# A change to a kernel

A Trainium2 kernel in raw Bass. Each change is traced through the code before it is run; then its result is given, and at the end why.

## The inputs

The reference program's inputs, by name, type and shape:

~~~text
L0_attn_hidden_states: float32 [4, 256, 512]
L0_attn_q_a_w: float32 [512, 192]
L0_attn_q_a_norm_w: float32 [192]
L0_attn_q_b_w: float32 [192, 6144]
L0_attn_kv_a_w: float32 [512, 128]
L0_attn_kv_a_norm_w: float32 [64]
L0_attn_kv_b_w: float32 [64, 8192]
L0_attn_o_w: float32 [4096, 512]
L0_attn_idx_wq_w: float32 [512, 2048]
L0_attn_idx_wk_w: float32 [512, 128]
L0_attn_idx_weights_w: float32 [512, 16]
L0_ffn_lora_A: float32 [8, 16, 512]
L0_ffn_lora_B: float32 [8, 512, 16]
L0_ffn_W: float32 [512, 512]
L0_ffn_bias: float32 [512]
L0_ffn_lora_weights: float32 [8]
L1_attn_freqs_cos: float32 [1, 64]
L1_attn_freqs_sin: float32 [1, 64]
L1_attn_wq: float32 [4096, 512]
L1_attn_wk: float32 [1024, 512]
L1_attn_wv: float32 [1024, 512]
L1_attn_wo: float32 [512, 4096]
L1_attn_k_cache: float32 [128, 32, 8, 128]
L1_attn_v_cache: float32 [128, 32, 8, 128]
L1_attn_block_idx: int32 [16]
L1_ffn_w1: float32 [1376, 512]
L1_ffn_w2: float32 [1376, 512]
L1_ffn_w3: float32 [512, 1376]
~~~

## The kernel

This version passes the check below. Parts that the changes do not touch are left out, as marked.

~~~python
from contextlib import ExitStack
import numpy as np
import concourse.bass as bass
from concourse import mybir
F32 = mybir.dt.float32
F32R = mybir.dt.float32r
BF16 = mybir.dt.bfloat16
I32 = mybir.dt.int32
ALU = mybir.AluOpType
ACT = mybir.ActivationFunctionType
AX_X = mybir.AxisListType.X
P = 128
D = 512
KT = D // P
B, S = 4, 256
T = B * S
# ... lines 17 to 21 left out
IDX_H, IDX_D, TOPK = 16, 128, 128
SCALE0 = float(NOPE + ROPE) ** -0.5
THETA = 10000.0
PROJ = Q_RANK + KV_RANK + ROPE + IDX_D + IDX_H
G0 = 4
NG0 = H0 // G0
# ... lines 28 to 30 left out
NKV, HD, REP = 8, 128, 4
BLOCK, NBLK, NSEL = 32, 128, 16
CT = NSEL * BLOCK // P
NKT = CT + S // P
NKEY = NKT * P
SCALE1 = float(HD) ** -0.5
WG = REP * HD + 2 * HD
FH = 1376
FC = (FH + P - 1) // P
FHP = FC * P
QB = 64
NF4 = np.array([-1.0, -0.6961928009986877, -0.5250730514526367, -0.39491748809814453, -0.28444138169288635,
                -0.18477343022823334, -0.09105003625154495, 0.0, 0.07958029955625534, 0.16093020141124725,
                0.24611230194568634, 0.33791524171829224, 0.44070982933044434, 0.5626170039176941,
                0.7229568362236023, 1.0], np.float32)
# ... lines 46 to 53 stand in the diff
def passes(pe, out, pairs, start=True, stop=True):
    n = len(pairs)
    for i, (w, x) in enumerate(pairs):
        last = pe.matmul(out, w, x, start=start and i == 0, stop=stop and i == n - 1)
    return last
def three(wh, wl, xh, xl):
    return [(wh, xh), (wh, xl), (wl, xh)]
def f32(ap):
    return ap.bitcast(F32)
class Norm:
    def __init__(self, c, ctx, name):
        self.c = c
        nc = c.nc
        sem = lambda n: c.sem(f"{name}_{n}")
        self.stats_done, self.stats_chain = sem("stats_done"), sem("stats_chain")
        self.var_ready, self.std_ready, self.rstd_chain = sem("var_ready"), sem("std_ready"), sem("rstd_chain")
        self.z_ready, self.z_turned = sem("z_ready"), sem("z_turned")
        self.hi_done, self.lo_done = sem("hi_done"), sem("lo_done")
        sb = lambda n, s, d=F32: ctx.enter_context(nc.sbuf_tensor(f"{name}_{n}", s, d))
        self.stats, self.mv = sb("stats", [P, TT, 6]), sb("mv", [P, TT, 2])
        self.tmp = sb("tmp", [P, 5, TT])
        self.z = sb("z", [P, 2, D])
    def vector(self, dve, after=lambda t: None):
# ... lines 77 to 99 left out
        cols = slice(t * P, (t + 1) * P)
# ... lines 101 to 119 left out
def newton(nc, dve, chain, v, std, r0, a, rstd):
# ... lines 121 to 127 left out
    dve.wait_ge(chain, 4)
    nc.vector.tensor_tensor(rstd, r0, a, ALU.mult).then_inc(chain, 1)
    dve.wait_ge(chain, 5)
def setup(c):
    nc = c.nc
    with ExitStack() as ctx:
# ... lines 134 to 140 stand in the diff
            def _(sp):
                sp.dma_start(la[:, :], c.ins["lora_a"]).then_inc(loaded, 16)
                sp.dma_start(lb[:, :], c.ins["lora_b"]).then_inc(loaded, 16)
                sp.dma_start(lw[:, :], c.ins["lora_w"].unsqueeze(1).broadcast_to([LORA_N, LORA_R]).unsqueeze(2)
# ... lines 145 to 153 stand in the diff
                pool.wait_ge(ident_made, 1)
                nc.gpsimd.affine_select(out=c.ident[:, :], in_=c.ident[:, :], compare_op=ALU.not_equal, fill=1.0,
                                        base=0, pattern=[[-1, P]], channel_multiplier=1).then_inc(ident_made, 1)
                nc.gpsimd.memset(c.zero_bf[:, :], 0.0).then_inc(ident_made, 1)
                pool.wait_ge(ident_made, 2)
                nc.gpsimd.tensor_copy(c.ident_bf[:, :], c.ident[:, :]).then_inc(ident_made, 1)
            @block.vector
            def _(dve):
                dve.wait_ge(loaded, 64)
                nc.vector.tensor_scalar(lb[:, :], lb[:, :], lw[:, 0:1], float(ALPHA) / LORA_R, ALU.mult, ALU.mult
                                        ).then_inc(scaled, 1)
# ... lines 165 to 267 stand in the diff
        sb = lambda n, s, d=F32: ctx.enter_context(nc.sbuf_tensor(n, s, d))
        rows, w3c, out = sb("tw_rows", [P, 2, D]), sb("tw_w3", [P, KT, P]), sb("tw_out", [P, 3, D])
        loaded, turned, copied, stored = c.sem("tw_loaded"), c.sem("tw_turned"), c.sem("tw_copied"), c.sem("tw_stored")
        with nc.Block() as block:
            @block.sync
# ... lines 273 to 282 stand in the diff
                                 out[:, :, :].rearrange("p m n -> p (m n)")).then_inc(stored, 16)
                sp.sem_inc(stored, 16)
                load(0)
                with sp.Fori(0, FC - 1) as i:
                    load(i + 1)
                    keep(i)
                keep(FC - 1)
                sp.wait_ge(stored, 16 * FC + 16)
            @block.tensor
# ... lines 292 to 298 stand in the diff
                            src = rows[:, m, k * P:(k + 1) * P] if m < 2 else w3c[:, k, :]
                            last = pe.transpose(c.bank(m)[:, k * P:(k + 1) * P], src, c.ident[:, :])
                    last.then_inc(turned, 1)
            @block.scalar
            def _(act):
                with act.Fori(0, FC) as i:
                    act.wait_ge(turned, i + 2)
                    act.wait_ge(stored, i * 16 + 16)
                    nc.scalar.activation(out[:, 0, :], c.bank(0), ACT.Copy).then_inc(copied, 1)
                    nc.scalar.activation(out[:, 1, :], c.bank(1), ACT.Copy).then_inc(copied, 1)
            @block.vector
            def _(dve):
# ... lines 311 to 328 stand in the diff
                    pe.wait_ge(norm.lo_done, t + 1)
                    if t >= 4:
                        pe.wait_ge(added, t - 3)
# ... lines 332 to 346 stand in the diff
            @block.vector
            def _(dve):
                def add(t):
                    dve.wait_ge(product, t + 1)
                    dve.wait_ge(biased, t + 1)
                    nc.vector.scalar_tensor_tensor(c.X[:, t, :], c.bank(2 + t % 4), 0.5, c.X[:, t, :],
# ... lines 353 to 359 stand in the diff
                norm.vector(dve, after)
                add(TT - 2)
                add(TT - 1)
def ffn1(c, name):
    nc = c.nc
    HALF = T // 2
    with ExitStack() as ctx:
        norm = Norm(c, ctx, name)
        sb = lambda n, s, d=F32: ctx.enter_context(nc.sbuf_tensor(f"{name}_{n}", s, d))
        raw = sb("raw", [P, 2, 3, D])
        wh, wl = sb("wh", [P, 2, 3, D], F32R), sb("wl", [P, 2, 3, D], F32R)
        act_g, h = sb("silu", [P, 2, D]), sb("h", [P, 2, D])
        hh, hl = sb("hh", [P, 2, D], F32R), sb("hl", [P, 2, D], F32R)
        sem = lambda n: c.sem(f"{name}_{n}")
# ... lines 374 to 376 left out
        h_done, h_hi, h_lo, down, summed, added = (sem("h"), sem("h_hi"), sem("h_lo"), sem("down"), sem("summed"),
                                                   sem("added"))
# ... lines 379 to 402 left out
            def _(sp):
                def load(n, par, half):
                    src = c.wd[bass.ds(n - half * FC, 1), :, :].rearrange("o p (m n) -> (o p) m n", m=3)
                    sp.wait_ge(in_lo, n + 1)
                    sp.dma_start(raw[:, par, 0:2, :], src[:, 0:2, :]).then_inc(in_loaded[par], 16)
                    sp.wait_ge(out_lo, n + 1)
                    sp.dma_start(raw[:, par, 2, :], src[:, 2, :]).then_inc(out_loaded[par], 16)
                for half in range(2):
                    chunks(sp, lambda n, par, nth: load(n, par, half), half)
# ... lines 412 to 514 left out
def latents(c):
    nc = c.nc
    with ExitStack() as ctx:
        norm = Norm(c, ctx, "lt_norm")
        sb = lambda n, s, d=F32: ctx.enter_context(nc.sbuf_tensor(f"lt_{n}", s, d))
        sem = lambda n: c.sem(f"lt_{n}")
        w = sb("w", [P, KT, PROJ])
        wh, wl = sb("wh", [P, KT, PROJ], F32R), sb("wl", [P, KT, PROJ], F32R)
# ... lines 523 to 525 left out
        w_loaded, w_hi, w_lo, tables = sem("w_loaded"), sem("w_hi"), sem("w_lo"), sem("tables")
        projected, copied, squared, ms_ready, rms_ready, chain = (sem("projected"), sem("copied"), sem("squared"),
                                                                  sem("ms"), sem("rms"), sem("chain"))
        turned_part, u_ready, u_turned, u_hi, u_lo = sem("part"), sem("u"), sem("u_turned"), sem("u_hi"), sem("u_lo")
        v_base, v_hi, iw_done = sem("v"), sem("v_hi"), sem("iw")
        KV0, KP0, IK0, IW0 = Q_RANK, Q_RANK + KV_RANK, Q_RANK + KV_RANK + ROPE, PROJ - IDX_H
        with nc.Block() as block:
# ... lines 533 to 544 left out
            def _(sp):
                sp.dma_start(w[:, :, :], c.ins["proj"].rearrange("(k p) n -> p k n", p=P)).then_inc(w_loaded, 16)
                sp.dma_start(qw[:, :], c.ins["q_norm"].partition_broadcast(P)).then_inc(tables, 16)
                sp.dma_start(kw[:, :], c.ins["kv_norm"].partition_broadcast(P)).then_inc(tables, 16)
                sp.dma_start(cos[:, :, :], c.ins["key_cos"].rearrange("(h p) n -> p h n", p=P)).then_inc(tables, 16)
                sp.dma_start(sin[:, :, :], c.ins["key_sin"].rearrange("(h p) n -> p h n", p=P)).then_inc(tables, 16)
            @block.gpsimd
            def _(pool):
                pool.wait_ge(w_hi, 1)
                nc.gpsimd.tensor_tensor(wl[:, :, :], w[:, :, :], f32(wh[:, :, :]), ALU.subtract).then_inc(w_lo, 1)
            @block.tensor
            def _(pe):
                def project(t):
# ... lines 558 to 560 left out
                    pairs = []
# ... lines 562 to 565 left out
                for t in range(TT):
                    norm.turn(pe, t)
                    if t == 1:
                        pe.wait_ge(w_lo, 1)
                    if t:
                        project(t - 1)
                project(TT - 1)
# ... lines 573 to 579 stand in the diff
                    last.then_inc(u_turned, 1)
            @block.scalar
            def _(act):
                act.wait_ge(w_loaded, 16)
                nc.scalar.activation(wh[:, :, :], w[:, :, :], ACT.Copy).then_inc(w_hi, 1)
# ... lines 585 to 590 left out
                act.wait_ge(ms_ready, 1)
# ... lines 592 to 600 stand in the diff
            def _(dve):
# ... lines 602 to 611 left out
                newton(nc, dve, chain, ms, rms, r0, a, rinv)
                dve.wait_ge(copied, TT)
                dve.wait_ge(tables, 64)
                nc.vector.tensor_scalar(c.IW[:, :, :], pj[:, :, IW0:PROJ], float(IDX_H) ** -0.5, float(IDX_D) ** -0.5,
# ... lines 616 to 625 stand in the diff
                    if t >= 2:
# ... lines 627 to 652 left out
def indexer(c):
    nc = c.nc
    with ExitStack() as ctx:
        sb = lambda n, s, d=F32: ctx.enter_context(nc.sbuf_tensor(f"ix_{n}", s, d))
        sem = lambda n: c.sem(f"ix_{n}")
        raw = sb("raw", [P, 2, KT, IDX_D])
        wh, wl = sb("wh", [P, 2, KT, IDX_D], F32R), sb("wl", [P, 2, KT, IDX_D], F32R)
# ... lines 660 to 663 left out
        loaded = [sem("loaded0"), sem("loaded1")]
        w_hi, w_lo, q_done, q_hi, q_lo = ( sem("w_hi"), sem("w_lo"), sem("q"), sem("q_hi"),
                                                  sem("q_lo"))
        scored, relued, summed = sem("scored"), sem("relu"), sem("summed")
        step = sem("step")
        base, masked, found, replaced, compared = sem("base"), sem("masked"), sem("found"), sem("replaced"), sem("same")
# ... lines 670 to 674 left out
        with nc.Block() as block:
            @block.sync
            def _(sp):
                def load(n, par, nth):
                    sp.wait_ge(w_lo, n + 1)
                    sp.dma_start(raw[:, par, :, :], c.ins["idx_wq"].rearrange("(k p) n -> p k n", p=P)
                                 [:, :, bass.ds(n * IDX_D, IDX_D)]).then_inc(loaded[par], 16)
                heads(sp, load)
            @block.gpsimd
            def _(pool):
                pool.sem_inc(w_lo, 2)
                nc.gpsimd.memset(c.mask[:, :, :, :], 0.0).then_inc(masked, 1)
                pool.wait_ge(masked, 1)
                nc.gpsimd.affine_select(out=c.mask[:, :, 0, :], in_=c.mask[:, :, 0, :], compare_op=ALU.is_ge, fill=NEG,
                                        base=0, pattern=[[0, B], [-1, S]], channel_multiplier=1).then_inc(masked, 1)
                def w_low(n, par, nth):
                    pool.wait_ge(w_hi, n + 1)
                    nc.gpsimd.tensor_tensor(wl[:, par, :, :], raw[:, par, :, :], f32(wh[:, par, :, :]), ALU.subtract
                                            ).then_inc(w_lo, 1)
                heads(pool, w_low)
                pool.wait_ge(summed, IDX_H * B + 2 * B)
                nc.gpsimd.affine_select(out=work[:, :, :], in_=score[:, :, :], compare_op=ALU.is_ge, fill=NEG,
                                        base=P, pattern=[[0, B], [-1, S]], channel_multiplier=1).then_inc(base, 1)
            @block.tensor
            def _(pe):
                pe.sem_inc(q_done, 2)
                def head(n, par):
                    pe.wait_ge(w_lo, n + 3)
                    pe.wait_ge(q_lo, n + 1)
                    pairs = []
# ... lines 705 to 707 left out
                    passes(pe, c.bank(par), pairs).then_inc(q_done, 1)
                def score_of(n, par):
                    pe.wait_ge(q_lo, n + 3)
# ... lines 711 to 717 stand in the diff
                heads(pe, lambda n, par, nth: (head(n, par), score_of(n, par)))
            @block.scalar
            def _(act):
                act.sem_inc(relued, 2)
                def head(n, par, nth):
                    act.wait_ge(loaded[par], nth * 16 + 16)
# ... lines 724 to 770 left out
def attention0(c):
    nc = c.nc
    NPR = G0 // 2
    NU = B * NPR
    NQ = 2 * G0
    HALF = T // 2
    with ExitStack() as ctx:
        sb = lambda n, s, d=F32: ctx.enter_context(nc.sbuf_tensor(f"a0_{n}", s, d))
        sem = lambda n: c.sem(f"a0_{n}")
# ... lines 780 to 790 left out
        w1h, w1l, w2 = sb("w1h", [P, G0, P], F32R), sb("w1l", [P, G0, P], F32R), sb("w2", [P, G0, P], F32R)
# ... lines 792 to 802 left out
        tables, loaded, absorbed, values_in = sem("tables"), sem("loaded"), sem("absorbed"), sem("values")
        w_hi, w_lo, raw_read, wo_hi, wo_lo = sem("w_hi"), sem("w_lo"), sem("raw_read"), sem("wo_hi"), sem("wo_lo")
# ... lines 805 to 810 left out
        projected, added, w_part = sem("projected"), sem("added"), sem("w_part")
# ... lines 812 to 817 stand in the diff
                sp.dma_start(cosq[pe_rows, :], c.ins["query_cos"]).then_inc(tables, 16)
                sp.dma_start(sinq[pe_rows, :], c.ins["query_sin"]).then_inc(tables, 16)
                with sp.Fori(0, NG0) as g:
                    sp.wait_ge(absorbed, g * 2 + 1)
                    sp.wait_ge(raw_read, g * 2 + 1)
                    sp.wait_ge(w_part, g * 2 + 1)
                    sp.dma_start(raw[:, :], c.ins["group0"][bass.ds(g, 1), :, :].rearrange("o p n -> (o p) n")
                                 ).then_inc(loaded, 16)
# ... lines 826 to 831 stand in the diff
                        n, par = g * NQ + k, k % 2
                        wide = sinq[pe_rows, :].unsqueeze(1).broadcast_to([64, 2, S])
# ... lines 834 to 838 left out
                        pool.wait_ge(q_cos, n + 1)
# ... lines 840 to 845 stand in the diff
                pe.sem_inc(q_prod, 1)
# ... lines 847 to 892 left out
                with pe.Fori(0, NG0) as g:
# ... lines 894 to 927 left out
                    for t in range(TT):
                        if t >= 4:
                            pe.wait_ge(added, g * TT + (t - 3 + 1))
                        pairs = []
# ... lines 932 to 934 left out
                        passes(pe, slot(t % 4), pairs).then_inc(projected, 1)
            @block.scalar
            def _(act):
# ... lines 938 to 943 stand in the diff
                    act.wait_ge(q_prod, g * NQ + 1)
                    absw = PR.rearrange("p (h c n) -> p h c n", h=G0, c=2)
                    for part, src in ((slice(0, 64), absw), (slice(64, 128), qpe)):
                        nc.scalar.activation(w1h[:, :, part], src[:, :, 0, :], ACT.Copy).then_inc(w_hi, 1)
                        nc.scalar.activation(w2[0:64, :, part], src[0:64, :, 1, :], ACT.Copy).then_inc(w_hi, 1)
                        nc.scalar.activation(w2t[64:128, :, part], src[64:128, :, 1, :], ACT.Copy).then_inc(w_hi, 1)
# ... lines 950 to 953 left out
                    def q_high(k):
# ... lines 955 to 960 left out
                        nc.scalar.activation(qh[:, h, toks], qf[:, k % 2, :], ACT.Copy).then_inc(q_hi, 1)
                    for k in range(NQ):
                        act.wait_ge(q_prod, g * NQ + (k + 2))
                        act.wait_ge(q_lo, g * NQ + (k + 1))
                        nc.scalar.activation(qf[0:64, k % 2, :], slot((k + 2) % 4)[0:64, :], ACT.Copy, scale=SCALE0
# ... lines 966 to 971 stand in the diff
                        act.wait_ge(maxed, n + 1)
                        act.wait_ge(turned, n + 1)
                        act.wait_ge(recd, n + 1)
                        for h in range(2):
                            for t in range(2):
                                w = (t + 1) * P
                                nc.scalar.activation(prob[:, s, h, t, 0:w], slot(2 * s + h)[:, t * S:t * S + w], ACT.Exp,
                                                     bias=nmax[:, s, 2 * h + t:2 * h + t + 1],
# ... lines 980 to 987 left out
                    for u in range(NU):
# ... lines 989 to 995 left out
                        nc.scalar.activation(p0h[:, :, :].rearrange("p h s -> p (h s)"), PT0, ACT.Copy).then_inc(pt_hi, 1)
                        nc.scalar.activation(p1[:, :, :].rearrange("p h s -> p (h s)"), PT1[:, 0:2 * P], ACT.Copy
                                             ).then_inc(pt_hi, 1)
# ... lines 999 to 1005 stand in the diff
                dve.sem_inc(w_part, 1)
# ... lines 1007 to 1009 left out
                dve.sem_inc(ot_done, 1)
# ... lines 1011 to 1016 stand in the diff
                    dve.wait_ge(w_hi, g * 6 + 6)
                    for part, src in ((slice(0, 64), absw), (slice(64, 128), qpe)):
                        nc.vector.tensor_tensor(w1l[:, :, part], src[:, :, 0, :], f32(w1h[:, :, part]), ALU.subtract
# ... lines 1020 to 1035 left out
                    for k in range(NQ):
# ... lines 1037 to 1041 left out
                        nc.vector.tensor_tensor(half(vc[pe_rows, par, :]), half(bank[pe_rows, :]),
                                                cosq[pe_rows, :].unsqueeze(1).broadcast_to([64, 2, S]), ALU.mult
                                                ).then_inc(q_cos, 1)
# ... lines 1045 to 1050 stand in the diff
                        dve.wait_ge(scored, n + 2)
                        dve.wait_ge(exped, n * 4 + 4)
                        nc.vector.tensor_reduce(nmax[:, s, :], c.banks(2 * s, 2).rearrange("p (a n) -> p a n", a=4),
                                                AX_X, ALU.max, negate=True).then_inc(maxed, 1)
# ... lines 1055 to 1064 left out
                    for u in range(NU):
# ... lines 1066 to 1071 left out
                        nc.vector.tensor_copy(recx[:, s, :, :, :],
                                              rec[:, s, :].rearrange("p (h t) -> p t h", h=2).unsqueeze(3)
                                              .broadcast_to([P, 2, 2, 64])).then_inc(spread, 1)
                        if u:
                            outputs(u - 1)
                        dve.wait_ge(pt_hi, n * 2 + 2)
# ... lines 1078 to 1087 stand in the diff
    def copy(sp):
        sp.dma_start(idx[:, :], c.ins["block_idx"].unsqueeze(0)).then_inc(listed, 16)
# ... lines 1090 to 1097 left out
class Group:
    def __init__(self, i, off):
        self.i, self.off = i, off
    def count(self, per, more):
        const = self.off * per + more
        return const if self.i is None else self.i * per + const
    def later(self, n=1):
        return Group(self.i, self.off + n)
    def row(self):
        return self.count(1, 0)
    def is_(self, n):
        return self.i is None and self.off == n
# ... lines 1110 to 1112 left out
def attention1(c):
# ... lines 1114 to 1118 left out
    HK = NKEY // 2
# ... lines 1120 to 1123 left out
        sb = lambda n, s, d=F32: ctx.enter_context(nc.sbuf_tensor(f"a1_{n}", s, d))
        sem = lambda n: c.sem(f"a1_{n}")
        raw, rot = sb("raw", [P, KT, WG]), sb("rot", [P, 4, REP + 1, HD // 2])
        fc, fs = sb("cos", [P, HD // 2]), sb("sin", [P, HD // 2])
        wh, wl = sb("wh", [P, KT, WG], F32R), sb("wl", [P, KT, WG], F32R)
# ... lines 1129 to 1138 left out
        tables, w_loaded, rotated, rot_part, w_hi, w_lo = (sem("tables"), sem("w_loaded"), sem("rotated"),
                                                           sem("rot_part"), sem("w_hi"), sem("w_lo"))
# ... lines 1141 to 1173 left out
        PER = len(order)
# ... lines 1175 to 1612 left out
def store(c):
    nc = c.nc
    stored = c.sem("stored")
    with nc.Block() as block:
        @block.sync
        def _(sp):
            sp.dma_start(c.out.rearrange("(t p) n -> p t n", p=P), c.X[:, :, :]).then_inc(stored, 16)
            sp.wait_ge(stored, 16)
def macaron(nc, ins, out):
    c = Chip()
    c.nc, c.ins, c.out = nc, ins, out
    with ExitStack() as whole:
        c.sems = []
        c.sem = lambda n: c.sems.append(nc.alloc_semaphore(name=n)) or c.sems[-1]
        sb = lambda ctx, n, s, d=F32: ctx.enter_context(nc.sbuf_tensor(n, s, d))
        c.psum = whole.enter_context(nc.psum_tensor("psum", [P, 8, 512], F32))
# ... lines 1629 to 1658 stand in the diff
                ffn1(c, "g0")
        with ExitStack() as l1:
            c.ZH, c.ZL = sb(l1, "ZH2", [P, KT, T], F32R), sb(l1, "ZL2", [P, KT, T], F32R)
# ... lines 1662 to 1673 left out
        def _(pool):
            pass
def zero(c):
    zeroed = c.sem("zeroed")
    with c.nc.Block() as block:
        @block.gpsimd
        def _(pool):
            c.nc.gpsimd.memset(c.zero_bf[:, :], 0.0).then_inc(zeroed, 1)
# ... lines 1682 to 1690 left out
def lay_out(a):
    np_ = lambda n: np.asarray(a[n])
# ... lines 1693 to 1705 left out
    scale = np.float32(SCALE0)
# ... lines 1707 to 1719 left out
    wq = np_("L1_attn_wq").reshape(NKV, REP * HD, D)
    wk, wv = (np_(f"L1_attn_w{x}").reshape(NKV, HD, D) for x in "kv")
    out["group1"] = np.concatenate([wq, wk, wv], axis=1).transpose(0, 2, 1)
# ... lines 1723 to 1730 stand in the diff
    from concourse.bass_utils import run_bass_kernel_spmd as _run
    nc = _bacc.Bacc("TRN2", target_bir_lowering=False, num_devices=1)
    arrays = {f"in_{n}": x for n, x in lay_out(inputs).items()}
    ins = {n[3:]: nc.dram_tensor(n, x.shape, mybir.dt.from_np(x.dtype), kind="ExternalInput").ap()
# ... lines 1735 to 1739 left out
~~~

## The check

Each version is built for the chip and then run in the instruction-level simulator with its race detector on. The run must end, and the outputs must be finite and agree with the reference within bounds. A version can fail by a data race, a semaphore race, a deadlock, NaN or inf, wrong values, a read of memory that it has not written, or a refusal by the build. The simulator fills memory that was never written with NaN and refuses most reads of bytes that still belong to an earlier tile.

## Change 1, to the kernel above

~~~diff
--- before.py
+++ after.py
@@ -46,8 +46,9 @@
 NF4_BOUNDS = (NF4[:-1] + NF4[1:]) * np.float32(0.5)
 NF4_STEPS = NF4[1:] - NF4[:-1]
 STEEP = 2.0 ** 60
-FLAT = FH * D // P
-QC = FLAT // 2
+NF_W1, NF_W2, NF_W3 = 0, FC * D, 2 * FC * D
+NF_PARTS = 3 * NG0
+NF_W = -(-(NF_W3 + 4 * FH) // (NF_PARTS * QB)) * QB
 SWAP16 = [(i + 16) % 32 for i in range(32)]
 class Chip:
     pass
@@ -134,7 +135,7 @@
         sb = lambda n, s, d=F32: ctx.enter_context(nc.sbuf_tensor(n, s, d))
         w_raw, la, lb, lw = sb("w_raw", [P, KT, D]), sb("lora_a", [P, D]), sb("lora_b", [P, D]), sb("lora_w", [P, 1])
         loaded, ident_made, scaled, merged = c.sem("su_loaded"), c.sem("su_ident"), c.sem("su_scaled"), c.sem("su_mm")
-        summed, hi_done, lo_done = c.sem("su_summed"), c.sem("su_hi"), c.sem("su_lo")
+        summed, kept = c.sem("su_summed"), c.sem("su_kept")
         x_loaded = c.sem("su_x")
         with nc.Block() as block:
             @block.sync
@@ -145,9 +146,11 @@
                              ).then_inc(loaded, 16)
                 sp.dma_start(w_raw[:, :, :], c.ins["w0"].rearrange("(k p) n -> p k n", p=P)).then_inc(loaded, 16)
                 sp.dma_start(c.X[:, :, :], c.ins["x"].rearrange("(t p) n -> p t n", p=P)).then_inc(x_loaded, 16)
-                sp.dma_start(c.bias[:, :], c.ins["bias"].partition_broadcast(P)).then_inc(x_loaded, 16)
                 sp.dma_start(c.nf_bias[:, :], c.ins["nf_bias"].partition_broadcast(P)).then_inc(x_loaded, 16)
-                sp.wait_ge(x_loaded, 48)
+                sp.wait_ge(summed, KT)
+                sp.dma_start(c.w0.rearrange("(k p) n -> p k n", p=P), w_raw[:, :, :]).then_inc(kept, 16)
+                sp.wait_ge(kept, 16)
+                sp.wait_ge(x_loaded, 32)
             @block.gpsimd
             def _(pool):
                 nc.gpsimd.memset(c.ident[:, :], 0.0).then_inc(ident_made, 1)
@@ -165,103 +168,89 @@
                 for k in range(KT):
                     dve.wait_ge(merged, k + 1)
                     nc.vector.tensor_tensor(w_raw[:, k, :], c.bank(k), w_raw[:, k, :], ALU.add).then_inc(summed, 1)
-                dve.wait_ge(hi_done, 1)
-                nc.vector.tensor_tensor(c.W0L[:, :, :], w_raw[:, :, :], f32(c.W0H[:, :, :]), ALU.subtract
-                                        ).then_inc(lo_done, 1)
-            @block.scalar
-            def _(act):
-                act.wait_ge(summed, KT)
-                nc.scalar.activation(c.W0H[:, :, :], w_raw[:, :, :], ACT.Copy).then_inc(hi_done, 1)
             @block.tensor
             def _(pe):
                 pe.wait_ge(scaled, 1)
                 for k in range(KT):
                     pe.matmul(c.bank(k), la[:, k * P:(k + 1) * P], lb[:, :], start=True, stop=True).then_inc(merged, 1)
-def dequant(c):
-    nc = c.nc
-    nb = QC // QB
-    steps = len(NF4_STEPS)
-    with ExitStack() as ctx:
-        sb = lambda n, s, d=F32: ctx.enter_context(nc.sbuf_tensor(n, s, d))
-        w, v, acc = sb("dq_w", [P, QC]), sb("dq_v", [P, QC]), sb("dq_acc", [P, QC])
-        rel = sb("dq_rel", [P, 3, QC])
-        amax, safe, inv = sb("dq_amax", [P, nb]), sb("dq_safe", [P, nb]), sb("dq_inv", [P, nb])
-        zeros = sb("dq_zeros", [P, D])
-        loaded, chain = c.sem("dq_loaded"), c.sem("dq_chain")
-        v_ready, rel_ready = c.sem("dq_v"), c.sem("dq_rel")
-        stored, zeroed, pad = c.sem("dq_stored"), c.sem("dq_zeroed"), c.sem("dq_pad")
-        blocks = lambda ap: ap.rearrange("p (b n) -> p b n", n=QB)
-        wide = lambda ap: ap.unsqueeze(2).broadcast_to([P, nb, QB])
-        PER = 3 + 1 + steps + 1
-        with nc.Block() as block:
-            @block.sync
-            def _(sp):
-                sp.wait_ge(zeroed, 1)
-                for k in range(2):
-                    sp.dma_start(c.dq12[k * FHP + FH:(k + 1) * FHP, :], zeros[0:FHP - FH, :]).then_inc(pad, 16)
-                for k in range(KT):
-                    sp.dma_start(c.dq3[k * P:(k + 1) * P, FH:FHP], zeros[:, 0:FHP - FH]).then_inc(pad, 16)
-                sp.wait_ge(pad, 16 * (2 + KT))
-                def load(n):
-                    m, i = n // 2, n % 2
-                    src = c.ins[("w1", "w2", "w3")[m]].rearrange("a b -> (a b)").rearrange("(p f) -> p f", p=P)
-                    sp.wait_ge(v_ready, n + 1)
-                    sp.dma_start(w[:, :], src[:, i * QC:(i + 1) * QC]).then_inc(loaded, 16)
-                load(0)
-                for n in range(6):
-                    m, i = n // 2, n % 2
-                    if n + 1 < 6:
-                        load(n + 1)
-                    sp.wait_ge(chain, (n + 2) * PER)
-                    if m < 2:
-                        flat = c.dq12[m * FHP:m * FHP + FH, :].rearrange("a b -> (a b)")
-                        sp.dma_start(flat.rearrange("(p f) -> p f", p=P)[:, i * QC:(i + 1) * QC], acc[:, :]
-                                     ).then_inc(stored, 16)
-                    else:
-                        sp.dma_start(c.dq3[:, 0:FH].rearrange("(p e) n -> p e n", e=4)[:, i * 2:i * 2 + 2, :],
-                                     acc[:, :].rearrange("p (e n) -> p e n", e=2)).then_inc(stored, 16)
-                sp.wait_ge(stored, 16 * 7)
-            @block.gpsimd
-            def _(pool):
-                nc.gpsimd.memset(zeros[:, :], 0.0).then_inc(zeroed, 1)
-            @block.scalar
-            def _(act):
-                with act.Fori(0, 6) as n:
-                    act.wait_ge(v_ready, n + 2)
-                    for s in range(steps):
-                        act.wait_ge(chain, n * PER + PER + 2 + s if s >= 3 else n * PER + 2 + s + steps)
-                        nc.scalar.activation(rel[:, s % 3, :], v[:, :], ACT.Relu,
-                                             bias=c.nf_bias[:, s:s + 1], scale=STEEP).then_inc(rel_ready, 1)
-            @block.vector
-            def _(dve):
-                dve.sem_inc(v_ready, 1)
-                dve.sem_inc(stored, 16)
-                dve.sem_inc(chain, PER)
-                dve.sem_inc(rel_ready, 1)
-                with dve.Fori(0, 6) as n:
-                    base = n * PER + PER
-                    dve.wait_ge(loaded, n * 16 + 16)
-                    dve.wait_ge(chain, base)
-                    nc.vector.tensor_reduce(amax[:, :], blocks(w[:, :]), AX_X, ALU.max, apply_absolute_value=True
-                                            ).then_inc(chain, 1)
-                    dve.wait_ge(chain, base + 1)
-                    nc.vector.tensor_scalar(safe[:, :], amax[:, :], 1e-37, None, ALU.max).then_inc(chain, 1)
-                    dve.wait_ge(chain, base + 2)
-                    nc.vector.reciprocal(inv[:, :], safe[:, :]).then_inc(chain, 1)
-                    dve.wait_ge(chain, base + 3)
-                    dve.wait_ge(rel_ready, n * steps + 1)
-                    nc.vector.tensor_tensor(blocks(v[:, :]), blocks(w[:, :]), wide(inv[:, :]), ALU.mult
-                                            ).then_inc(v_ready, 1)
-                    dve.wait_ge(stored, n * 16 + 16)
-                    nc.vector.memset(acc[:, :], float(NF4[0])).then_inc(chain, 1)
-                    for s in range(steps):
-                        dve.wait_ge(chain, base + 4 + s)
-                        dve.wait_ge(rel_ready, n * steps + s + 2)
-                        nc.vector.scalar_tensor_tensor(acc[:, :], rel[:, s % 3, :], float(NF4_STEPS[s]), acc[:, :],
-                                                       ALU.min, ALU.add).then_inc(chain, 1)
-                    dve.wait_ge(chain, base + 4 + steps)
-                    nc.vector.tensor_tensor(blocks(acc[:, :]), blocks(acc[:, :]), wide(amax[:, :]), ALU.mult
-                                            ).then_inc(chain, 1)
+class Dequant:
+    STEPS = len(NF4_STEPS)
+    SLOTS = 3 * STEPS
+    def __init__(self, c, ctx):
+        self.c = c
+        nc, nb = c.nc, NF_W // QB
+        sb = lambda n, s: ctx.enter_context(nc.sbuf_tensor(f"dq_{n}", s, F32))
+        sem = lambda n: c.sem(f"dq_{n}")
+        self.v, self.acc, self.rel = sb("v", [P, 3, NF_W]), sb("acc", [P, 3, NF_W]), sb("rel", [P, 3, NF_W])
+        self.amax, self.safe, self.inv = sb("amax", [P, 3, nb]), sb("safe", [P, nb]), sb("inv", [P, nb])
+        self.loaded, self.stored = [sem(f"loaded{j}") for j in range(3)], [sem(f"stored{j}") for j in range(3)]
+        self.prepared, self.v_ready, self.acc_ready = sem("prepared"), sem("v_ready"), sem("acc_ready")
+        self.rel_ready, self.stepped, self.finished, self.carry = (sem("rel_ready"), sem("stepped"), sem("finished"),
+                                                                   sem("carry"))
+    def load(self, act, g, j):
+        act.wait_ge(self.rel_ready, g.count(self.SLOTS, self.STEPS * max(j - 2, 0) + 1))
+        act.dma_start(self.v[:, j % 3, :], self.c.ins["nf"][:, bass.ds(g.count(3 * NF_W, j * NF_W), NF_W)]
+                      ).then_inc(self.loaded[j % 3], 16)
+    def store(self, act, g, j):
+        act.wait_ge(self.finished, g.count(3, j + 4))
+        act.dma_start(self.c.dq[:, bass.ds(g.count(3 * NF_W, (j + 1) * NF_W), NF_W)], self.acc[:, j % 3, :]
+                      ).then_inc(self.stored[j % 3], 16)
+    def scalar_begin(self, act):
+        act.sem_inc(self.rel_ready, 1)
+        for j in range(2):
+            act.sem_inc(self.stored[j], 16)
+            self.load(act, Group(None, 0), j)
+    def scalar(self, act, g, slot):
+        if slot >= self.SLOTS:
+            return
+        j, s = divmod(slot, self.STEPS)
+        if s == 0:
+            self.load(act, g, j + 2)
+            act.wait_ge(self.v_ready, g.count(3, j + 1))
+        if s == 8:
+            self.store(act, g, j - 1)
+        act.wait_ge(self.stepped, g.count(self.SLOTS, slot + 1))
+        self.c.nc.scalar.activation(self.rel[:, s % 3, :], self.v[:, j, :], ACT.Relu,
+                                    bias=self.c.nf_bias[:, s:s + 1], scale=STEEP).then_inc(self.rel_ready, 1)
+    def pool_begin(self, pool):
+        pool.sem_inc(self.stepped, 3)
+        self.c.nc.gpsimd.memset(self.acc[:, 2, :], 0.0).then_inc(self.finished, 3)
+    def pool(self, pool, g, slot):
+        if slot >= self.SLOTS:
+            return
+        j, s = divmod(slot, self.STEPS)
+        if s == 0:
+            pool.wait_ge(self.acc_ready, g.count(3, j + 1))
+        pool.wait_ge(self.stepped, g.count(self.SLOTS, slot + 3))
+        pool.wait_ge(self.rel_ready, g.count(self.SLOTS, slot + 2))
+        pool.sem_inc(self.carry, 1)
+        self.c.nc.gpsimd.scalar_tensor_tensor(self.acc[:, j, :], self.rel[:, s % 3, :], float(NF4_STEPS[s]),
+                                              self.acc[:, j, :], ALU.min, ALU.add).then_inc(self.stepped, 1)
+    def blocks(self, ap):
+        return ap.rearrange("p (b n) -> p b n", n=QB)
+    def prepare(self, dve, g, j):
+        nc, b = self.c.nc, j % 3
+        n = lambda more, per=1: g.count(3 * per, j * per + more)
+        wide = lambda ap: ap.unsqueeze(2).broadcast_to([P, NF_W // QB, QB])
+        v = self.blocks(self.v[:, b, :])
+        dve.wait_ge(self.loaded[b], g.count(16, 16 * (j // 3 + 1)))
+        dve.wait_ge(self.finished, n(1))
+        nc.vector.tensor_reduce(self.amax[:, b, :], v, AX_X, ALU.max, apply_absolute_value=True
+                                ).then_inc(self.prepared, 1)
+        dve.wait_ge(self.prepared, n(1, 3))
+        nc.vector.tensor_scalar(self.safe[:, :], self.amax[:, b, :], 1e-37, None, ALU.max).then_inc(self.prepared, 1)
+        dve.wait_ge(self.prepared, n(2, 3))
+        nc.vector.reciprocal(self.inv[:, :], self.safe[:, :]).then_inc(self.prepared, 1)
+        dve.wait_ge(self.prepared, n(3, 3))
+        nc.vector.tensor_tensor(v, v, wide(self.inv[:, :]), ALU.mult).then_inc(self.v_ready, 1)
+        dve.wait_ge(self.stored[b], g.count(16, 16 * (j // 3 + 1)))
+        nc.vector.memset(self.acc[:, b, :], float(NF4[0])).then_inc(self.acc_ready, 1)
+    def finish(self, dve, g, j):
+        nc = self.c.nc
+        wide = self.amax[:, j, :].unsqueeze(2).broadcast_to([P, NF_W // QB, QB])
+        acc = self.blocks(self.acc[:, j, :])
+        dve.wait_ge(self.stepped, g.count(self.SLOTS, self.STEPS * (j + 1) + 3))
+        nc.vector.tensor_tensor(acc, acc, wide, ALU.mult).then_inc(self.finished, 1)
 def turn_weights(c):
     nc = c.nc
     with ExitStack() as ctx:
@@ -273,10 +262,11 @@
             def _(sp):
                 def load(i):
                     sp.wait_ge(turned, i + 1)
-                    sp.dma_start(rows[:, :, :], c.dq12.rearrange("(m h) n -> h m n", m=2)[bass.ds(i * P, P), :, :]
-                                 ).then_inc(loaded, 16)
-                    sp.dma_start(w3c[:, :, :], c.dq3.rearrange("(k p) h -> p k h", p=P)[:, :, bass.ds(i * P, P)]
-                                 ).then_inc(loaded, 16)
+                    w12 = c.dq[:, NF_W:NF_W + NF_W3].rearrange("p (m n) -> p m n", m=2)
+                    sp.dma_start(rows[:, :, :], w12[:, :, bass.ds(i * D, D)]).then_inc(loaded, 16)
+                    for k in range(KT):
+                        sp.dma_start(w3c[:, k, :], c.dq[:, bass.ds(i * P + (NF_W + NF_W3 + k * FH), P)]
+                                     ).then_inc(loaded, 16)
                 def keep(i):
                     sp.wait_ge(copied, i * 3 + 3)
                     sp.dma_start(c.wd[bass.ds(i, 1), :, :].rearrange("o p n -> (o p) n"),
@@ -292,7 +282,7 @@
             def _(pe):
                 pe.sem_inc(turned, 1)
                 with pe.Fori(0, FC) as i:
-                    pe.wait_ge(loaded, i * 32 + 32)
+                    pe.wait_ge(loaded, i * 80 + 80)
                     pe.wait_ge(stored, i * 16 + 16)
                     for m in range(3):
                         for k in range(KT):
@@ -311,18 +301,29 @@
                 with dve.Fori(0, FC) as i:
                     dve.wait_ge(turned, i + 2)
                     dve.wait_ge(stored, i * 16 + 16)
-                    nc.vector.tensor_copy(out[:, 2, :], c.bank(2)).then_inc(copied, 1)
+                    nc.vector.tensor_copy(out[:, 2, :].rearrange("p (t q e) -> p t e q", t=2, e=2),
+                                          c.bank(2).rearrange("p (t e q) -> p t e q", t=2, e=2)).then_inc(copied, 1)
 def ffn0(c, name, beside=None):
     nc = c.nc
     with ExitStack() as ctx:
         norm = Norm(c, ctx, name)
         product, biased, added = c.sem(f"{name}_product"), c.sem(f"{name}_biased"), c.sem(f"{name}_added")
+        sb = lambda n, s, d=F32: ctx.enter_context(nc.sbuf_tensor(f"{name}_{n}", s, d))
+        w, wh, wl, bias = (sb("w", [P, KT, D]), sb("wh", [P, KT, D], F32R), sb("wl", [P, KT, D], F32R),
+                           sb("bias", [P, D]))
+        w_loaded, bias_loaded, w_hi, w_lo = (c.sem(f"{name}_{n}") for n in ("w_loaded", "bias_loaded", "w_hi", "w_lo"))
         job = beside(c, ctx) if beside else None
         with nc.Block() as block:
             @block.sync
             def _(sp):
+                sp.dma_start(w[:, :, :], c.w0.rearrange("(k p) n -> p k n", p=P)).then_inc(w_loaded, 16)
+                sp.dma_start(bias[:, :], c.ins["bias"].partition_broadcast(P)).then_inc(bias_loaded, 16)
                 if job:
                     job(sp)
+            @block.gpsimd
+            def _(pool):
+                pool.wait_ge(w_hi, 1)
+                nc.gpsimd.tensor_tensor(wl[:, :, :], w[:, :, :], f32(wh[:, :, :]), ALU.subtract).then_inc(w_lo, 1)
             @block.tensor
             def _(pe):
                 def product_of(t):
@@ -332,15 +333,19 @@
                     pairs = []
                     for k in range(KT):
                         zh, zl = (z[:, k, t * P:(t + 1) * P] for z in (c.ZH, c.ZL))
-                        pairs += three(zh, zl, c.W0H[:, k, :], c.W0L[:, k, :])
+                        pairs += three(zh, zl, wh[:, k, :], wl[:, k, :])
                     passes(pe, c.bank(2 + t % 4), pairs).then_inc(product, 1)
                 for t in range(TT):
                     norm.turn(pe, t)
+                    if t == 1:
+                        pe.wait_ge(w_lo, 1)
                     if t:
                         product_of(t - 1)
                 product_of(TT - 1)
             @block.scalar
             def _(act):
+                act.wait_ge(w_loaded, 16)
+                nc.scalar.activation(wh[:, :, :], w[:, :, :], ACT.Copy).then_inc(w_hi, 1)
                 norm.scalar_std(act)
                 for t in range(TT):
                     norm.scalar_hi(act, t)
@@ -353,7 +358,8 @@
                                                    ALU.mult, ALU.add).then_inc(added, 1)
                 def after(t):
                     dve.wait_ge(norm.z_ready, t + 1)
-                    nc.vector.scalar_tensor_tensor(c.X[:, t, :], c.bias[:, :], 0.5, c.X[:, t, :],
+                    dve.wait_ge(bias_loaded, 16)
+                    nc.vector.scalar_tensor_tensor(c.X[:, t, :], bias[:, :], 0.5, c.X[:, t, :],
                                                    ALU.mult, ALU.add).then_inc(biased, 1)
                     if t >= 2:
                         add(t - 2)
@@ -573,7 +579,7 @@
                 for t in range(TT):
                     pe.wait_ge(u_ready, t + 1)
                     if t >= 2:
-                        pe.wait_ge(u_lo, t - 1)
+                        pe.wait_ge(u_lo, 2 * t - 2)
                     for k in range(4):
                         last = pe.transpose(c.bank(4 + t % 2)[:, k * P:(k + 1) * P], u[:, t % 2, k * P:(k + 1) * P],
                                             c.ident[:, :])
@@ -592,9 +598,11 @@
                 nc.scalar.activation(tmp[:, 1, :], tmp[:, 0, :], ACT.Sqrt).then_inc(rms_ready, 1)
                 for t in range(TT):
                     act.wait_ge(u_turned, t + 1)
+                    bank = c.bank(4 + t % 2)
                     nc.scalar.activation(c.UH[:, :, t * P:(t + 1) * P],
-                                         c.bank(4 + t % 2).rearrange("p (k n) -> p k n", k=4), ACT.Copy
+                                         bank[:, 0:3 * P].rearrange("p (k n) -> p k n", k=3), ACT.Copy
                                          ).then_inc(u_hi, 1)
+                    nc.scalar.activation(c.IKH[:, t * P:(t + 1) * P], bank[:, 3 * P:], ACT.Copy).then_inc(u_hi, 1)
                 act.wait_ge(v_base, TT + 1)
                 nc.scalar.activation(c.VH[:, :, :], c.V[:, :, :], ACT.Copy).then_inc(v_hi, 1)
             @block.vector
@@ -616,10 +624,12 @@
                                         ALU.mult, ALU.mult).then_inc(iw_done, 1)
                 dve.wait_ge(v_base, 1)
                 def u_low(t):
-                    dve.wait_ge(u_hi, t + 1)
-                    cols = slice(t * P, (t + 1) * P)
-                    nc.vector.tensor_tensor(c.UL[:, :, cols], c.bank(4 + t % 2).rearrange("p (k n) -> p k n", k=4),
+                    dve.wait_ge(u_hi, 2 * t + 2)
+                    cols, bank = slice(t * P, (t + 1) * P), c.bank(4 + t % 2)
+                    nc.vector.tensor_tensor(c.UL[:, :, cols], bank[:, 0:3 * P].rearrange("p (k n) -> p k n", k=3),
                                             f32(c.UH[:, :, cols]), ALU.subtract).then_inc(u_lo, 1)
+                    nc.vector.tensor_tensor(c.IKL[:, cols], bank[:, 3 * P:], f32(c.IKH[:, cols]), ALU.subtract
+                                            ).then_inc(u_lo, 1)
                 parts = 0
                 for t in range(TT):
                     row, par, x = u[:, t % 2, :], t % 2, pj[:, t, :]
@@ -711,7 +721,7 @@
                     pe.wait_ge(relued, n + 1)
                     for b in range(B):
                         q = [x[:, par, b * P:(b + 1) * P] for x in (qh, ql)]
-                        k = [x[:, 3, b * S:(b + 1) * S] for x in (c.UH, c.UL)]
+                        k = [x[:, b * S:(b + 1) * S] for x in (c.IKH, c.IKL)]
                         out = c.bank(2 + 2 * par + b // 2)[:, (b % 2) * S:(b % 2 + 1) * S]
                         last = passes(pe, out, three(*q, *k))
                     last.then_inc(scored, 1)
@@ -812,6 +822,9 @@
         slot = lambda k: c.bank(k)
         PT0, PT1, PO, PR = c.bank(4), c.bank(5), c.bank(6), c.bank(7)
         pe_rows = slice(64, 128)
+        beside = Dequant(c, ctx)
+        product_slots = lambda k: range(2 * k, 2 * k + 2)
+        unit_slots = lambda u: range(2 * NQ + 4 * u, 2 * NQ + 4 * u + 4)
         with nc.Block() as block:
             @block.sync
             def _(sp):
@@ -826,6 +839,7 @@
             @block.gpsimd
             def _(pool):
                 pool.sem_inc(q_full, 2)
+                beside.pool_begin(pool)
                 pool.wait_ge(tables, 32)
                 with pool.Fori(0, NG0) as g:
                     for k in range(NQ):
@@ -840,6 +854,11 @@
                         pool.wait_ge(q_lo, n + 1)
                         nc.gpsimd.tensor_tensor(qf[pe_rows, par, :], vc[pe_rows, par, :], sw[pe_rows, par, :], ALU.add
                                                 ).then_inc(q_full, 1)
+                        for slot_ in product_slots(k):
+                            beside.pool(pool, Group(g, 0), slot_)
+                    for u in range(NU):
+                        for slot_ in unit_slots(u):
+                            beside.pool(pool, Group(g, 0), slot_)
             @block.tensor
             def _(pe):
                 pe.sem_inc(absorbed, 1)
@@ -938,6 +957,7 @@
                 act.sem_inc(r_copied, 1)
                 act.sem_inc(exped, 8)
                 act.sem_inc(o_hi, 1)
+                beside.scalar_begin(act)
                 act.wait_ge(tables, 32)
                 with act.Fori(0, NG0) as g:
                     act.wait_ge(absorbed, g * 2 + 2)
@@ -966,6 +986,8 @@
                                              ).then_inc(q_plain, 1)
                         if k:
                             q_high(k - 1)
+                        for slot_ in product_slots(k):
+                            beside.scalar(act, Group(g, 0), slot_)
                     q_high(NQ - 1)
                     def exps(u):
                         n, s = g * NU + u, u % 2
@@ -999,7 +1021,13 @@
                         act.wait_ge(r_turned, n + 1)
                         act.wait_ge(ot_done, n + 1)
                         nc.scalar.activation(rs[:, u % 2, :], PR[:, 0:S], ACT.Copy).then_inc(r_copied, 1)
+                        for slot_ in unit_slots(u):
+                            beside.scalar(act, Group(g, 0), slot_)
                     o_high(NU - 1)
+                beside.store(act, Group(None, NG0), -1)
+                for j in range(3):
+                    act.wait_ge(beside.stored[j], 16 * NG0 + 16)
+                    act.wait_ge(beside.loaded[j], 16 * NG0 + (16 if j < 2 else 0))
             @block.vector
             def _(dve):
                 dve.sem_inc(raw_read, 1)
@@ -1011,6 +1039,7 @@
                 dve.sem_inc(o_lo, 1)
                 dve.sem_inc(added, 1)
                 dve.sem_inc(scored, 1)
+                beside.prepare(dve, Group(None, 0), 0)
                 dve.wait_ge(tables, 32)
                 with dve.Fori(0, NG0) as g:
                     absw = PR.rearrange("p (h c n) -> p h c n", h=G0, c=2)
@@ -1045,6 +1074,8 @@
                         nc.vector.stream_shuffle(sw[pe_rows, par, :], bank[pe_rows, :], SWAP16).then_inc(q_swap, 1)
                         if k:
                             q_low(k - 1)
+                        if k == 4:
+                            beside.prepare(dve, Group(g, 0), 1)
                     q_low(NQ - 1)
                     def maxes(u):
                         n, s = g * NU + u, u % 2
@@ -1078,10 +1109,15 @@
                         nc.vector.tensor_tensor(p0l[:, :, :].rearrange("p h s -> p (h s)"), PT0,
                                                 f32(p0h[:, :, :]).rearrange("p h s -> p (h s)"), ALU.subtract
                                                 ).then_inc(pt_lo, 1)
+                        if u in (1, 5):
+                            beside.finish(dve, Group(g, 0), u // 4)
+                        if u in (2, 6):
+                            beside.prepare(dve, Group(g, 0), 2 + u // 4)
                     outputs(NU - 1)
                     for t in range(TT):
                         dve.wait_ge(projected, g * TT + (t + 2))
                         nc.vector.tensor_tensor(c.X[:, t, :], slot(t % 4), c.X[:, t, :], ALU.add).then_inc(added, 1)
+                    beside.finish(dve, Group(g, 0), 2)
 def gather(c, ctx):
     idx = ctx.enter_context(c.nc.sbuf_tensor("ga_idx", [1, NSEL], I32))
     listed, copied = c.sem("ga_listed"), c.sem("ga_copied")
@@ -1629,30 +1665,30 @@
         c.bank = lambda i: c.psum[:, i, :]
         c.banks = lambda i, n: c.psum[:, i:i + n, :].rearrange("p a n -> p (a n)")
         dram = lambda n, s: nc.dram_tensor(n, s, F32, kind="Internal").ap()
-        c.dq12, c.dq3 = dram("dq12", (2 * FHP, D)), dram("dq3", (D, FHP))
+        c.w0 = dram("w_joint", (D, D))
+        c.dq = dram("dequantised", (P, (NF_PARTS + 1) * NF_W))
         c.wd = dram("wd", (FC, P, 3 * D))
         c.ks, c.vs = dram("k_chosen", (NSEL * BLOCK, NKV * HD)), dram("v_chosen", (NSEL * BLOCK, NKV * HD))
         c.X = sb(whole, "X", [P, TT, D])
         c.ident = sb(whole, "ident", [P, P])
         with ExitStack() as ctx:
             c.ident_bf, c.zero_bf = sb(ctx, "ident_bf", [P, P], BF16), sb(ctx, "zero_bf", [P, D], BF16)
-            c.bias, c.nf_bias = sb(ctx, "bias", [P, D]), sb(ctx, "nf_bias", [P, len(NF4_STEPS)])
-            c.W0H, c.W0L = sb(ctx, "W0H", [P, KT, D], F32R), sb(ctx, "W0L", [P, KT, D], F32R)
+            c.nf_bias = sb(ctx, "nf_bias", [P, len(NF4_STEPS)])
             setup(c)
-            dequant(c)
-            turn_weights(c)
             with ExitStack() as l0:
-                c.UH, c.UL = sb(l0, "UH", [P, 4, T], F32R), sb(l0, "UL", [P, 4, T], F32R)
+                c.UH, c.UL = sb(l0, "UH", [P, 3, T], F32R), sb(l0, "UL", [P, 3, T], F32R)
                 c.V = sb(l0, "V", [P, TT, 192])
                 c.VH, c.VL = sb(l0, "VH", [P, TT, 192], F32R), sb(l0, "VL", [P, TT, 192], F32R)
                 c.IW, c.mask = sb(l0, "IW", [P, TT, IDX_H]), sb(l0, "mask", [P, B, 2, S], BF16)
                 with ExitStack() as z:
                     c.ZH, c.ZL = sb(z, "ZH0", [P, KT, T], F32R), sb(z, "ZL0", [P, KT, T], F32R)
+                    c.IKH, c.IKL = sb(z, "IKH", [P, T], F32R), sb(z, "IKL", [P, T], F32R)
                     ffn0(c, "f0", beside=gather)
                     latents(c)
                     indexer(c)
                 attention0(c)
             recycle(c)
+            turn_weights(c)
             with ExitStack() as l0:
                 c.ZH, c.ZL = sb(l0, "ZH1", [P, KT, T], F32R), sb(l0, "ZL1", [P, KT, T], F32R)
                 ffn0(c, "f1")
@@ -1723,8 +1759,12 @@
     out["wo1"] = np_("L1_attn_wo").T
     out["k_cache"], out["v_cache"] = (np_(f"L1_attn_{x}_cache").reshape(NBLK, BLOCK, NKV * HD) for x in "kv")
     out["block_idx"] = np_("L1_attn_block_idx")
-    for i in "123":
-        out[f"w{i}"] = np_(f"L1_ffn_w{i}")
+    rows = lambda w: np.concatenate([w, np.zeros((FHP - FH, D), w.dtype)]).reshape(FC, P, D).transpose(1, 0, 2)
+    w3 = np_("L1_ffn_w3").reshape(2, P, 2, FH).transpose(1, 0, 2, 3)
+    out["nf"] = np.zeros((P, (NF_PARTS + 2) * NF_W), w3.dtype)
+    for at, w in ((NF_W1, rows(np_("L1_ffn_w1"))), (NF_W2, rows(np_("L1_ffn_w2"))), (NF_W3, w3)):
+        w = w.reshape(P, -1)
+        out["nf"][:, at:at + w.shape[1]] = w
     return {n: np.ascontiguousarray(x) for n, x in out.items()}
 def kernel(**inputs):
     import concourse.bacc as _bacc
~~~

### Trace

1. The diff, in order.
- Constants: `NF_W1..NF_W3`, `NF_PARTS`, `NF_W` replace `FLAT`, `QC`.
- `setup`: `W0H/W0L` go; the merged `w_raw` is stored to DRAM `c.w0` on `kept`; the `x_loaded` target becomes 32.
- `dequant` becomes class `Dequant`: `v`, `acc`, `rel` (three slots each) and 13 semaphores.
- `turn_weights`: reads `c.dq` with five DMAs per trip; the `out[:, 2, :]` copy is permuted.
- `ffn0`: loads `w` and `bias` and splits `w` into `wh/wl`; Pool gets a body.
- `latents`, `indexer`: the fourth slice of `UH/UL` becomes `IKH/IKL`; `u_hi/u_lo` count 2 per tile.
- `attention0`: Dequant work is placed on Activation, Pool and Vector.
- `macaron`, `lay_out`: allocations, call order, and a new `nf` input.

2. `setup`. Does the store to `c.w0` read finished sums? `sp.wait_ge(summed, KT)` follows four increments, one per k. `kept` is waited at 16. `x_loaded` has two DMAs left, X and `nf_bias`, so 32. The removed `hi_done` wait goes together with its producer.

3. `ffn0`. Activation waits `w_loaded` 16 and writes `wh`; Pool waits `w_hi` 1 and writes `wl`; the tensor queue waits `w_lo` 1 at t=1, before `product_of(0)`. Every later product comes behind that wait. Both Pool operands are SBUF. `bias_loaded` is waited in `after`. `c.w0` is DRAM, so the f1 call finds it too. Closed.

4. `latents`. After tile t, `u_hi` is 2t+2, and `u_low` waits exactly that. Bank `4 + t % 2` is rewritten at t once tile t-2 is subtracted: 2(t-2)+2 = 2t-2, the new wait. Trips: t=2 waits 2, t=7 waits 12. Vector reads the bank only after both Activation copies, so the bank stays ordered. `indexer` reads `IKH/IKL`, and both live in the same `z` scope. Whether left-out lines index slice 3 of `UH` cannot be seen.

5. Layout. `NF_W3` = 2·11·512 = 11264; with 4·1376 = 5504 the total is 16768. H0 is left out, so take NG0=8 as an example: 24 parts, `NF_W` = 11·64 = 704, 24·704 = 16896. NG0=4 gives 1408 and again 16896. All boundaries are multiples of 64. Row 256t+2q+e of w3 sits in partition q, so two rows of 1376 make 43 whole blocks, as flat blocks of 64 require. The transposed bank has order (t e q) and the copy writes (t q e). That restores the row number.

6. Does the last w3 read leave written data? At i=10, k=3 it ends at 11264+4128+1408 = 16800, below 16896. For k<3 the columns past 1376 hold the next row's values instead of zeros. These pad columns meet hidden rows 1376..1407; `rows` pads w1 and w2 there with zeros, so silu times up should be zero and the finite values drop out. The zero tail dequantises to 0: amax 0, inv 1e37, v 0. Five DMAs give 80 per trip, matched by `i * 80 + 80`; `turned >= i + 1` guards the overwrite.

7. Loads. `scalar_begin` loads chunks 0 and 1; group g loads j=2,3,4. The highest chunk is 3(NG0-1)+4 = NF_PARTS+1, inside NF_PARTS+2. Overwriting the buffer of chunk 3g+j-1 waits `rel_ready` 45g+15j+1, all of its activations. `prepare` waits: chunk 0 `loaded[0]` 16; (g,2) `loaded[2]` 16g+16, from slot 0; (g,3) `loaded[0]` 16g+32, from slot 15. Final waits match: 16·NG0+16, +16, +0.

8. Ring of `rel`. `stepped` starts at 3. Activation slot n waits n+1, so Pool step n-3 is done. Pool waits `rel_ready` n+2 (start 1 plus n+1 activations) and `stepped` n+3 for its own previous `acc`. As 15 is divisible by 3, `s % 3` continues across chunks. The schedule offers 16+32 = 48 slots and 45..47 return.

9. Finish and store. Pool's memset of `acc[2]` raises `finished` by 3. Could a Vector finish meet the wait meant for it? `prepare(0,0)` waits `finished` 1 on Vector before any finish, so only the memset can. Store (g,-1) waits 3g+3, (g,0) 3g+4, (g,1) 3g+5, each equal to 3 plus the finished chunks. `prepare` waits 3g+j+1, the finish of chunk 3g+j-3, before `amax` is rewritten. `stored`: (g,3) waits `stored[0]` 16g+32, i.e. the seed plus g+1 stores; (g,2) waits `stored[2]` 16g+16. Chunk c goes to part c+1, and `turn_weights` starts at `NF_W`.

10. Is `inv` rewritten while the previous multiply reads it? The new reciprocal waits `prepared` from instructions issued after that multiply on Vector, whose queue the Trainium skill (TensorE page) calls strict FIFO. It is an overwrite after a read; the skill's stale case is a read after a write, and those all have waits here. Closed on that.

11. Deadlock. Group g: Activation slot 8 (k=4) waits `finish(g-1,2)`, Vector's last act of group g-1, needing nothing from g. Slot 15 (k=7) needs `prepare(g,1)`, run by Vector at k=4. Vector's `finish(g,0)` at u=1 needs Pool slot 14, from k=7. Slot 23 (Activation u=1) stores after that finish; in that iteration Activation has already given `pt_hi` and the `rs` copy. Slot 30 (u=3) needs `prepare(g,2)` from u=2. Slot 38 (u=5) needs `finish(g,1)` from u=5, which needs Pool slot 29. `prepare(g,3)` at u=6 needs the slot 23 store. `finish(g,2)` needs slot 44, given at u=7. In the products, Pool step 2k follows `qf` of k, while Activation slots of k need Pool only up to 2k-2. No cycle in the printed lines.

12. Legality. `scalar_tensor_tensor` on Pool has SBUF operands only; the Trainium skill does not say whether Pool takes it. `then_inc(self.finished, 3)` on a memset departs from the skill overview's statement that compute semaphores count by 1; whether the build enforces that is unknown.

13. Space. Resident memory loses 16 KiB of `W0H/W0L`, 2 KiB of bias and 8 KiB of `UH/UL`: 26624 bytes. With NG0=8, Dequant takes 3·8448+132+44+44 = 25564 bytes, so `attention0` shrinks. With a smaller NG0 it would grow; H0 is unseen and the full total cannot be formed. `ffn0` grows, but beside few large tensors.

14. Weighing. No race, miscount or cycle was found. The riskiest new access is Activation's DMA into `v` while earlier chunks are in use, closed by the `rel_ready` wait in `load`. What remains is unseen: H0 with the space, other uses of slice 3, and acceptance of the Pool instruction. The forecast is a pass.

Verdict before the run: it passes the check (chance of passing: 80 in 100).

### Result

The version was refused by the build.

~~~text
ValueError: I-1401: Engine Pool is invalid for TensorScalarPtr instruction. Must be DVE. A scalar_tensor_tensor runs only on the Vector engine (DVE), and the compiler refuses the program. Use nc.vector.scalar_tensor_tensor
  line 1689, in macaron: attention0(c)
  line 839, in attention0: @block.gpsimd
  line 858, in _: beside.pool(pool, Group(g, 0), slot_)
  line 227, in pool: self.c.nc.gpsimd.scalar_tensor_tensor(self.acc[:, j, :], self.rel[:, s % 3, :], float(NF4_STEPS[s]),
~~~

## Trying a fix

The message refuses one instruction: the `nc.gpsimd.scalar_tensor_tensor` in `Dequant.pool`, line 227, reached from line 858 in the Pool body of `attention0`. The build takes that form on the Vector engine only. Change 1 brought it in; the removed `dequant` issued it from `nc.vector`, as the other printed uses do. Step 12 left its legality open. This repair forms `min(rel, step) + acc` on Pool, where the change's schedule puts it. The clamp can be a `tensor_scalar`, in place in `rel`, and the sum a `tensor_tensor`, which Pool already runs. The sum reads what the clamp wrote, so it needs a wait. `carry` is raised once per slot and never waited for: the clamp can raise it, with target slot + 1.

~~~diff
--- before.py
+++ after.py
@@ -224,7 +224,9 @@
         pool.wait_ge(self.stepped, g.count(self.SLOTS, slot + 3))
         pool.wait_ge(self.rel_ready, g.count(self.SLOTS, slot + 2))
-        pool.sem_inc(self.carry, 1)
-        self.c.nc.gpsimd.scalar_tensor_tensor(self.acc[:, j, :], self.rel[:, s % 3, :], float(NF4_STEPS[s]),
-                                              self.acc[:, j, :], ALU.min, ALU.add).then_inc(self.stepped, 1)
+        self.c.nc.gpsimd.tensor_scalar(self.rel[:, s % 3, :], self.rel[:, s % 3, :], float(NF4_STEPS[s]), None,
+                                       ALU.min).then_inc(self.carry, 1)
+        pool.wait_ge(self.carry, g.count(self.SLOTS, slot + 1))
+        self.c.nc.gpsimd.tensor_tensor(self.acc[:, j, :], self.rel[:, s % 3, :], self.acc[:, j, :], ALU.add
+                                       ).then_inc(self.stepped, 1)
     def blocks(self, ap):
         return ap.rearrange("p (b n) -> p b n", n=QB)
~~~

The refused form is gone. `carry` grows by 45 per group, so slot + 1 beyond 45g is exact. `stepped` still rises once per slot, after the sum, so Activation cannot overwrite `rel` early, and no space is added. The main new risk is that the build also refuses an immediate `tensor_scalar` with `min` on Pool. Faults that the refusal hid, such as the SBUF total or the increment of 3 on `finished`, weigh less. A pass is more likely than not. Chance of passing: 80 in 100.

The patched version failed with a data race.

~~~text
RaceCondition: Serialization hazard (Pool instruction with Q7 core 0 reading SBUF partitions 64-79 then Pool instruction with Q7 core 4 reading SBUF partitions 64-79): the earlier instruction is Pool instruction #34 and engine Pool is only synchronized with Pool instructions through #33 when the current instruction issues; two Q7 cores both reading, or both writing, the same 16 SBUF partitions at the same time can corrupt data and hang the Pool engine (seen on trn2 hardware). Make the Pool engine wait for the earlier instruction's completion before it issues the current one.
Earlier instruction:
I-1386 :  PL TensorTensor wait:S[a0_q_lo]>=R[Pool_tmp_1379] out=[dt.float32@a0_qf_set+65536:[[1024, 64], [1, 512]]] in=[dt.float32@a0_vc_set+65536:[[1024, 64], [1, 512]], dt.float32@a0_sw_set+65536:[[1024, 64], [1, 512]]] op=AluOpType.add  update:S[a0_q_full]++1
Current instruction:
[cut]
~~~

### A second try, on top of the first

The run shows the refusal gone: the version builds, and a hazard that the refusal hid now shows. The earlier instruction, #34, adds `vc` and `sw` into `qf` on `pe_rows`, so its Q7 cores count from partition 64 and core 0 has 64-79. The current one is cut; by core 4 on 64-79 it starts at partition 0, likely the first clamp of `beside.pool`. Pool is synchronized only through #33. Change 1 put these full-height instructions beside the half-height ones. A repair has to wait both ways. `q_full` starts at 2 and likely gains one per product, so n + 3 covers the add. For the way back, each sum is waited for after its issue, at slot + 4, which replaces the wait of slot + 3 before it; the memset of `acc` gets a wait on `finished` at 3.

~~~diff
--- before.py
+++ after.py
@@ -216,4 +216,6 @@
         pool.sem_inc(self.stepped, 3)
         self.c.nc.gpsimd.memset(self.acc[:, 2, :], 0.0).then_inc(self.finished, 3)
+        pool.wait_ge(self.finished, 3)
+        pool.wait_ge(self.stepped, 3)
     def pool(self, pool, g, slot):
         if slot >= self.SLOTS:
@@ -222,5 +224,4 @@
         if s == 0:
             pool.wait_ge(self.acc_ready, g.count(3, j + 1))
-        pool.wait_ge(self.stepped, g.count(self.SLOTS, slot + 3))
         pool.wait_ge(self.rel_ready, g.count(self.SLOTS, slot + 2))
         self.c.nc.gpsimd.tensor_scalar(self.rel[:, s % 3, :], self.rel[:, s % 3, :], float(NF4_STEPS[s]), None,
@@ -229,4 +230,5 @@
         self.c.nc.gpsimd.tensor_tensor(self.acc[:, j, :], self.rel[:, s % 3, :], self.acc[:, j, :], ALU.add
                                        ).then_inc(self.stepped, 1)
+        pool.wait_ge(self.stepped, g.count(self.SLOTS, slot + 4))
     def blocks(self, ap):
         return ap.rearrange("p (b n) -> p b n", n=QB)
@@ -857,4 +859,5 @@
                         nc.gpsimd.tensor_tensor(qf[pe_rows, par, :], vc[pe_rows, par, :], sw[pe_rows, par, :], ALU.add
                                                 ).then_inc(q_full, 1)
+                        pool.wait_ge(q_full, n + 3)
                         for slot_ in product_slots(k):
                             beside.pool(pool, Group(g, 0), slot_)
~~~

Every switch between the two start partitions on Pool now has a wait for the earlier instruction. The waits are for Pool's own issued work, so they add no cycle, and slot + 4 is the seed of 3 plus slot + 1 sums. The chief risk is `q_full`: a left-out line that also raises it would make n + 3 too weak and leave the race. A fault later in the run may also still be hidden. A pass is likelier than not. Chance of passing: 80 in 100.

The patched version passed the check.

The run confirms that the build takes both Pool instructions and that the race report is gone; the patched version was not run on a chip. The patch cures the fault and keeps the work on Pool. One `q_full` increment per product was a guess at left-out lines, and `n + 3` rests on it. Given up is any overlap across a change of start partition. No run tested the two waits in `pool_begin` alone; `stepped` at 3 only awaits Pool's own seed.

## Why change 1 failed

The first rule is the build's own: `scalar_tensor_tensor` runs on Vector, where the removed `dequant` issued it.

The second, whose breach the refusal hid, concerns Pool. Its Q7 cores are counted from the operand's start partition, so instructions that start at 64 and at 0 give the same 16 partitions to different cores. The Trainium skill (GPSIMD page) states that consecutive Pool instructions are no barrier between cores, so only a wait for the earlier one's completion or an explicit drain separates them. Before the change no full-height Pool work stood in the printed lines of the group loop. The later instruction of the race report is not printed; that it is work of `beside.pool` is read from its core and partitions and from the code order.

On a chip. The build refuses this version, so no program exists and nothing reaches a chip.

The trace in hindsight. Step 12 met the very line, checked that its operands lie in SBUF, and left open whether Pool takes the instruction. Step 14 listed that as unseen and still forecast a pass. The printed code gave a warning: every other printed `scalar_tensor_tensor`, in `ffn0` and in the removed `dequant`, is issued as `nc.vector`, while the printed Pool work is `tensor_tensor`, `memset`, `tensor_copy` and `affine_select`. The Trainium skill (VectorE page) names `scalar_tensor_tensor` in its list of instructions whose inputs the compiler back end compares. None of this proves the refusal, but it made the risk larger than the forecast allowed.

Step 12's other doubt, `then_inc(self.finished, 3)`, is no build fault: the patched version keeps it. Step 8 left out `carry`, incremented by Pool with no printed wait.

Step 14 also found no race, but the trace never compared the partitions of neighbouring Pool instructions. Step 11 placed Pool's slots behind the `qf` add of the same product and asked about deadlock alone. The question to add there was whether Pool waits for that add to complete before it starts at another partition. Steps 7 and 9 hold in their counts.

To carry over. When a change moves an instruction from one engine to another, check that the instruction itself is allowed on the new engine, as well as where its operands lie; `scalar_tensor_tensor` is refused on Pool, while here a `tensor_scalar` with `ALU.min` and a `tensor_tensor` with `ALU.add`, with a wait between them, pass there.
